# A change to a kernel

A Trainium2 kernel in raw Bass. Each change is traced through the code before it is run; then its result is given, and at the end why.

## The inputs

From the reference program:

~~~python
kernel_name = 'mk_perceiver_d1_seqx_r4_b5f8c8'
~~~

The reference program's inputs, by name, type and shape:

~~~text
x: float32 [64, 32, 256]
ctx_768: float32 [64, 257, 192]
L0_xattn_Wq: float32 [256, 256]
L0_xattn_bq: float32 [256]
L0_xattn_Wk: float32 [192, 256]
L0_xattn_bk: float32 [256]
L0_xattn_Wv: float32 [192, 256]
L0_xattn_bv: float32 [256]
L0_xattn_Wo: float32 [256, 256]
L0_xattn_bo: float32 [256]
L0_attn_W: float32 [256, 256]
L0_attn_proj: float32 [256]
L0_attn_concat_w: float32 [256, 512]
L0_attn_concat_b: float32 [256]
L0_ffn_Wg: float32 [8, 256]
L0_ffn_W1: float32 [8, 1024, 256]
L0_ffn_b1: float32 [8, 1024]
L0_ffn_Wo: float32 [256, 512]
L0_ffn_bo: float32 [256]
~~~

## The kernel

This version passes the check below. Parts that the changes do not touch are left out, as marked.

~~~python
from contextlib import ExitStack
import numpy as np
import concourse.bass as bass
from concourse import mybir
ALU = mybir.AluOpType
ACT = mybir.ActivationFunctionType
AX = mybir.AxisListType
F32 = mybir.dt.float32
F32R = mybir.dt.float32r
F16 = mybir.dt.float16
I32 = mybir.dt.int32
T, NQ, C, CK, NK = 64, 32, 256, 192, 257
# ... lines 13 to 15 left out
NTILE = NT // 128
# ... lines 17 to 19 left out
E, HF = 8, 512
# ... lines 21 to 33 left out
C_ONE = 498
# ... lines 35 to 37 left out
C_END = 659
# ... lines 39 to 67 left out
def build(nc, d, out, vx_d, w1_d, y_d, g_d):
    ctx = ExitStack()
    with ctx:
        def sem(name):
            return ctx.enter_context(nc.semaphore(name))
        S4 = ctx.enter_context(nc.psum_tensor("scores", [128, 4, 512], F32))
        B = [S4[:, i, :] for i in range(4)]
        B += [ctx.enter_context(nc.psum_tensor(f"bank{i}", [128, 512], F32)) for i in range(4, 8)]
        top = [0]
        def area(start, end):
            top[0] = [BASE + int(start * KB), BASE + int(end * KB)]
        def put(name, shape, dt=F32):
            size = 2 if dt == F16 else 4
            for n in shape[1:]:
                size *= n
            size = -(-size // 32) * 32
            at, end = top[0]
            assert at + size <= end, (name, at + size - end)
            top[0][0] += size
            return nc.alloc_sbuf_tensor_at(name, shape, dt, offset=at)
        area(0, 27)
        cst = put("cst", [128, C_END])
        xb = put("xb", [128, NTILE, C])
# ... lines 91 to 93 left out
        mv = put("mv", [128, NTILE, 2])
        rs = put("rs", [128, NTILE])
        epw = put("epw", [128, 2, NTILE])
        WgT = put("WgT", [128, 2, E])
        gl = put("gl", [128, NTILE, E])
        g8 = put("g8", [128, NTILE, E])
# ... lines 100 to 103 left out
        gs = put("gs", [128, 4, NTILE])
        cmb = put("cmb", [128, 2, NTILE])
# ... lines 106 to 154 left out
        s_cl = sem("s_cl")
# ... lines 156 to 204 left out
        uses = [(("t", 0, k), s_t0e, k + 1) for k in range(2)] + [(("q", 0, m), s_qe, m + 1) for m in range(2)]
# ... lines 206 to 224 left out
        with nc.Block() as block:
            @block.sync
            def _(sp):
# ... lines 228 to 232 left out
                sp.dma_start(cst[:, :], d["cst"]).then_inc(s_c, 16)
# ... lines 234 to 277 left out
                for j in range(3, NPAIR):
# ... lines 279 to 296 left out
                    if j == 22:
                        sp.wait_ge(s_t0, 8)
                        sp.dma_start(xb[0:64, :, :], xbd[0]).then_inc(s_xb, 16)
                        sp.dma_start(xb[64:128, :, :], xbd[1]).then_inc(s_xb, 16)
            @block.gpsimd
            def _(g):
                g.memset(epw[:, 0, :], EPS).then_inc(s_ep, 1)
                g.memset(epw[:, 1, :], -0.5).then_inc(s_ep, 1)
                g.memset(vx[:, :, :, 32:33], 1.0).then_inc(s_v1, 1)
                g.memset(Vs[:, :, :, :, 32:33], 1.0).then_inc(s_v1, 1)
                def rstd(c):
# ... lines 308 to 311 left out
                    g.tensor_tensor(rs[:, k], mv[:, k, 1], epw[:, 0, k], ALU.add).then_inc(s_ep, 1)
                    g.wait_ge(s_ep, 3 + c)
                    g.tensor_tensor(rs[:, k], rs[:, k], epw[:, 1, k], ALU.pow).then_inc(s_rs, 1)
                    g.wait_ge(s_rs, c + 1)
                def wlow(n, h):
# ... lines 317 to 319 left out
                    g.tensor_tensor(lo[:, c], wA[:, n % 2, c], hi[:, c].bitcast(F32), ALU.subtract).then_inc(s_wsd, 1)
                    g.wait_ge(s_wsd, 2 * n + h + 1)
                rstd(0)
                def split(j, n):
# ... lines 324 to 336 left out
                    else:
                        g.wait_ge(s_lo, 2 * j + 1)
                        g.tensor_tensor(hA[64:128, b, 1, :, :], cx[64:128, b, 1, :, :],
                                        hA[64:128, b, 1, :, :].bitcast(F32), ALU.subtract).then_inc(s_lo, 1)
# ... lines 341 to 372 left out
                for i in range(T + 2):
# ... lines 374 to 388 left out
                    if i % 2 and 0 <= q < 2 * E:
                        g.wait_ge(w_h, q + 1)
                        g.tensor_tensor(whl[q % 2][:, 1, :], wst[q % 2][:, :], whl[q % 2][:, 0, :].bitcast(F32),
                                        ALU.subtract).then_inc(w_l, 1)
# ... lines 393 to 400 left out
                    if 47 <= i < 47 + NTILE:
                        m = i - 47
                        g.tensor_tensor(xb[:, m, :], xb[:, m, :], base[:, :], ALU.add).then_inc(s_xbb, 1)
                        g.wait_ge(s_xbb, m + 1)
            @block.vector
            def _(v):
                def stats(c):
# ... lines 408 to 410 left out
                    for n in range(4 * c, 4 * c + 4):
                        v.wait_ge(s_st, n + 1)
                        v.bn_aggr(mv[:, n, :], st[:, n, :]).then_inc(s_mv, 1)
                def xnorm(c):
                    v.wait_ge(s_mv, 4 * c + 4)
                    v.wait_ge(s_rs, c + 1)
                    for n in range(4 * c, 4 * c + 4):
                        v.tensor_scalar(xa[:, n, :], xa[:, n, :], mv[:, n, 0:1], rs[:, n:n + 1],
                                        ALU.subtract, ALU.mult).then_inc(s_xn, 1)
                def qevac(c):
                    for m in range(2):
                        v.wait_ge(s_q, 2 * c + m + 1)
                        v.tensor_scalar(qT[:, m, 512 * c:512 * c + 512], held("q", c, m)[:, :], bcol[:, m:m + 1], 0.25,
                                        ALU.add, ALU.mult).then_inc(s_qe, 1)
# ... lines 425 to 430 left out
                v.tensor_tensor(wL[:, :, :], wA[:, :, :], wH[:, :, :].bitcast(F32), ALU.subtract).then_inc(s_wl, 1)
# ... lines 432 to 436 left out
                v.tensor_tensor(base[:, :], B[1][:, 0:C], bcc[:, 0, :], ALU.add).then_inc(s_basee, 1)
                def clip(i, p):
# ... lines 439 to 442 left out
                    v.tensor_scalar(Pm[:, i % 2, 2 * p:2 * p + 2, :], S4[:, 2 * p:2 * p + 2, 0:NK], -CLAMP, CLAMP,
                                    ALU.max, ALU.min).then_inc(s_cl, 1)
                def negmax(i, p):
                    v.wait_ge(s_cl, 2 * i + p + 1)
# ... lines 447 to 454 left out
                def total(i):
# ... lines 456 to 459 left out
                    v.tensor_tensor(Os[:, i % 2, :, :].rearrange("p a b -> p (a b)"), pO[:, 0:4 * VC],
                                    tm[:, i % 2, :, :].rearrange("p a b -> p (a b)"), ALU.add).then_inc(s_oa, 1)
                def recip(i):
                    v.wait_ge(s_oa, i + 1)
                    v.reciprocal(rc[:, i % 2, :], Os[:, i % 2, :, 32]).then_inc(s_rc, 1)
# ... lines 465 to 468 left out
                def bias_rows():
# ... lines 470 to 473 left out
                    v.tensor_tensor(bt[:, :], bcc[:, 1, :], bR[:, 0:C].bitcast(F32), ALU.subtract).then_inc(s_br, 1)
# ... lines 475 to 478 left out
                    v.scalar_tensor_tensor(out=bR[:, 0:C], in0=bt[:, :], scalar=ident[:, 1:2],
                                           in1=bR[:, C:2 * C].bitcast(F32), op0=ALU.mult, op1=ALU.add).then_inc(s_br, 1)
# ... lines 481 to 505 left out
            def _(a):
# ... lines 507 to 570 left out
            def _(t):
                t.wait_ge(s_c, 48)
                def take(*key):
                    n = spot[key]
                    if n >= 3:
                        _, s, val = uses[n - 3]
                        t.wait_ge(s, val)
                    return B[4 + n % 3]
# ... lines 579 to 612 left out
                def scores(i):
                    t.wait_ge(s_qb, i + 1)
                    t.wait_ge(s_ke, 2 * i + 2)
                    if i:
                        t.wait_ge(s_cl, 2 * i)
                    for g in range(4):
                        r = slice(32 * g, 32 * g + 32)
                        for m in range(2):
                            mm = t.matmul(B[g][64 * m:64 * m + 64, 0:NKP], QF[r, i % 2, m, :], kT[r, i % 2, m, :],
                                          start=True, stop=True, skip_group_check=True)
                        if g % 2:
                            mm.then_inc(s_s, 1)
                def transp(i, p):
                    b = take("p", i, p)
# ... lines 627 to 632 left out
                def weigh(i):
# ... lines 634 to 638 left out
                    first = True
                    for p in range(2):
                        t.wait_ge(s_pte[p], i + 1)
                        for gg in range(2):
                            g = 2 * p + gg
                            for c in range(2):
                                for h in range(2):
                                    r = slice(64 * h, 64 * h + 64)
                                    mm = t.matmul(pO[r, VC * g:VC * g + VC], PT[:, i % 2, p, 2 * gg + c, r],
                                                  Vs[:, i % 4, c, 4 * h + g, :], start=first, stop=(c == 1),
# ... lines 649 to 658 stand in the diff
                                      start=True, stop=True, skip_group_check=True)
                    return mm
                qturn(0)
                qproj(0)
                t.wait_ge(s_w, 16 * 6)
                t.wait_ge(s_w3, 16 * 5)
                for k in range(2):
                    K = 128 - 64 * k
                    mm = t.matmul(B[0][0:T, 0:C], c256[0:K, k, :], wA[0:K, k, C:2 * C], start=(k == 0), stop=(k == 1))
                mm.then_inc(s_vx, 1)
                for k in range(2):
                    mm = t.matmul(B[1][:, 0:C], bcol[:, 4 + k:5 + k].broadcast_to([128, 128]), Wo[:, k, :],
# ... lines 671 to 701 left out
        xn = put("xn", [128, 4, C])
# ... lines 703 to 708 left out
        yn = put("yn", [128, 4, C])
        gh = put("gh", [128, 2, 512])
        nb = put("nb", [128, 2, NTILE])
        u_y = sem("u_y")
        u_x = sem("u_x")
        u_st = sem("u_st")
        u_mv = sem("u_mv")
        u_r = sem("u_r")
        u_rs = sem("u_rs")
        u_xn = sem("u_xn")
# ... lines 719 to 734 left out
        u_o = sem("u_o")
        u_z = sem("u_z")
# ... lines 737 to 740 left out
        f_mv = sem("f_mv")
        f_r = sem("f_r")
        f_rs = sem("f_rs")
        f_yn = sem("f_yn")
        f_yd = sem("f_yd")
        f_t = sem("f_t")
        f_hi = sem("f_hi")
        f_g = sem("f_g")
# ... lines 749 to 761 stand in the diff
                uses += [(("h", c, m), u_he, 2 * c + m + 1) for m in range(2)]
            if k < 4:
# ... lines 764 to 782 stand in the diff
                sp.wait_ge(s_ote, T)
                def load_expert(e):
# ... lines 785 to 791 stand in the diff
                    sp.wait_ge(w_s[p], 128)
                for e in range(5):
                    load_expert(e)
                sp.wait_ge(u_y, 8)
                load_expert(5)
                for c in range(3):
                    store_y(c)
                sp.wait_ge(u_o, 8)
# ... lines 800 to 806 stand in the diff
                t.wait_ge(s_w2, 48)
                t.wait_ge(s_wsd, 6)
                t.wait_ge(s_br, 5)
                def take(*key):
                    n = place[key]
                    if n >= 8:
                        _, s, val = uses[n - 8]
                        t.wait_ge(s, val)
                    return B[n % 8]
                def attended(c):
                    for h in range(2):
                        b = take("y", c, h)
                        for jj in range(2):
                            j = 4 * c + 2 * h + jj
                            for m in range(2):
                                mm = t.matmul(b[:, C * jj:C * jj + C], OT[:, m, 128 * j:128 * j + 128], Wo[:, m, :],
                                              start=(m == 0), stop=(m == 1))
                        mm.then_inc(u_y, 1)
                def hidden(c):
                    t.wait_ge(u_tl, 2 * c + 2)
                    for m in range(2):
                        b = take("h", c, m)
                        e = 0
                        for h in range(2):
                            s = slice(128 * m, 128 * m + 128)
                            for w, x in ((0, xTh), (1, xTh), (0, xTl)):
                                mm = t.matmul(b[:, :], WaR[:, w, h, s], x[:, c % 2, h, :], start=(e == 0), stop=(e == 5))
                                e += 1
                        mm.then_inc(u_h, 1)
                def turned(c):
# ... lines 837 to 843 stand in the diff
                    b = take("s", c)
                    for h in range(2):
                        t.wait_ge(u_he, 2 * c + h + 1)
                        for r in range(2):
                            mm = t.matmul(b[64 * r:64 * r + 64, 0:256].rearrange("p (j s) -> p j s", s=64),
                                          bcol[:, 6 + h:7 + h].broadcast_to([128, 64]),
                                          hp[:, h, :].rearrange("p (j r s) -> p j r s", r=2, s=64)[:, :, r, :],
                                          start=(h == 0), stop=(h == 1), skip_group_check=True)
                    mm.then_inc(u_sc, 1)
                def products(c):
                    for h in range(2):
                        b = take("Y", c, h)
                        e = 0
                        for jj in range(2):
                            s = slice(256 * h + 128 * jj, 256 * h + 128 * jj + 128)
                            for i in range(2):
                                for x, w in ((xTh, 0), (xTh, 1), (xTl, 0)):
                                    mm = t.matmul(b[:, C * jj:C * jj + C], x[:, c % 2, i, s], WcR[:, w, i, C:2 * C],
                                                  start=(e == 0), stop=(e == 11), skip_group_check=True)
                                    e += 1
                        mm.then_inc(u_yp, 1)
                def direct(c):
                    for h in range(2):
                        b = take("ay", c, h)
                        t.matmul(b[:, :], oneR[:, :], bR[:, :], start=True, stop=False, skip_group_check=True)
                        for jj in range(2):
                            s = slice(256 * h + 128 * jj, 256 * h + 128 * jj + 128)
                            for i in range(2):
# ... lines 872 to 883 stand in the diff
                        b = bank("ay", c, h)
                        for jj in range(2):
                            j = 2 * h + jj
# ... lines 887 to 907 stand in the diff
                        hidden(c)
                    if k < 4:
# ... lines 910 to 923 stand in the diff
                def link(ins):
                    cnt[0] += 1
                    ins.then_inc(u_ch, 1)
                    v.wait_ge(u_ch, cnt[0])
                def bc(ap):
                    return ap.unsqueeze(2).broadcast_to([128, 4, E])
                def first(c):
                    for h in range(2):
                        v.wait_ge(u_y, 2 * c + h + 1)
                        j = 4 * c + 2 * h
                        v.tensor_tensor(xb[:, j:j + 2, :], bank("y", c, h)[:, :].rearrange("p (a c) -> p a c", a=2),
                                        xb[:, j:j + 2, :], ALU.add).then_inc(u_x, 1)
                    for j in range(4):
                        v.wait_ge(u_x, 2 * c + j // 2 + 1)
                        v.bn_stats(st[:, 4 * c + j, :], xb[:, 4 * c + j, :]).then_inc(u_st, 1)
                    for j in range(4 * c, 4 * c + 4):
                        v.wait_ge(u_st, j + 1)
                        v.bn_aggr(mv[:, j, :], st[:, j, :]).then_inc(u_mv, 1)
                def lowered(c):
                    if c >= 2:
                        v.wait_ge(u_o, 2 * (c - 1))
                    for h in range(2):
# ... lines 946 to 953 stand in the diff
                    v.wait_ge(u_sc, c + 1)
                    if c:
                        v.wait_ge(u_a, 2 * c)
                    v.tensor_tensor(L[:, :, :], bank("s", c)[:, 0:256].rearrange("p (j s) -> p j s", s=64),
                                    cst[:, C_MN:C_MN + 64].unsqueeze(1).broadcast_to([128, 4, 64]), ALU.add
                                    ).then_inc(u_l, 1)
                    v.wait_ge(u_l, c + 1)
                    v.tensor_reduce(sm[:, 0, :], L[:, :, :], AX.X, ALU.max, negate=True).then_inc(u_nm, 1)
                def weighted(c):
                    v.wait_ge(u_ex, 4 * c + 4)
                    link(v.reciprocal(sm[:, 2, :], sm[:, 1, :]))
# ... lines 965 to 967 left out
                    for h in range(2):
                        r = slice(64 * h, 64 * h + 64)
                        v.tensor_tensor(Ab[r, :, 64 * h:64 * h + 64], L[r, :, :],
                                        sm[r, 2, :].unsqueeze(2).broadcast_to([64, 4, 64]), ALU.mult).then_inc(u_a, 1)
                def third(c):
                    v.wait_ge(u_b2, c + 1)
                    for h in range(2):
                        v.wait_ge(u_z, 2 * c + h + 1)
                        j = 4 * c + 2 * h
                        v.scalar_tensor_tensor(out=xb[:, j:j + 2, :],
                                               in0=zs[:, h, :].rearrange("p (a c) -> p a c", a=2), scalar=m01,
                                               in1=xb[:, j:j + 2, :], op0=ALU.mult, op1=ALU.add).then_inc(u_x3, 1)
                    for j in range(4 * c, 4 * c + 4):
                        v.wait_ge(u_x3, j // 2 + 1)
                        v.bn_stats(st[:, j, :], xb[:, j, :]).then_inc(f_st, 1)
                    for j in range(4 * c, 4 * c + 4):
                        v.wait_ge(f_st, j + 1)
                        v.bn_aggr(mv[:, j, :], st[:, j, :]).then_inc(f_mv, 1)
                def gate(c):
                    k = slice(4 * c, 4 * c + 4)
                    v.wait_ge(f_g, c + 1)
# ... lines 989 to 1002 stand in the diff
                        v.wait_ge(f_gt, 8 * c + j - 4 * c + 1)
                        v.max_index(gi[:, j, :], g8[:, j, :], gl[:, j, :]).then_inc(f_gt, 1)
                    v.wait_ge(f_gt, 8 * c + 8)
                    link(v.tensor_copy(gs[:, 0:2, k], gi[:, k, 0:2].rearrange("p n a -> p a n")))
                    iot = cst[:, C_IOTA:C_IOTA + 8].unsqueeze(1).broadcast_to([128, 4, E])
                    v.tensor_tensor(oh[:, 0, k, :], iot, bc(gs[:, 0, k]), ALU.is_equal)
                    link(v.tensor_tensor(oh[:, 1, k, :], iot, bc(gs[:, 1, k]), ALU.is_equal))
                    link(v.tensor_tensor(Mk[:, k, :], oh[:, 0, k, :], oh[:, 1, k, :], ALU.add))
# ... lines 1011 to 1029 stand in the diff
                        lowered(k)
                    if 0 <= k - 1 < 4:
                        masked(k - 1)
                    if k < 4:
# ... lines 1034 to 1043 stand in the diff
                g.memset(Ab[:, :, :], 0.0).then_inc(u_az, 1)
                def scales(n, c, moments, step, done):
# ... lines 1046 to 1062 stand in the diff
                def normed(c):
                    a.wait_ge(u_rs, c + 1)
# ... lines 1065 to 1071 stand in the diff
                def final_norm(c):
                    a.wait_ge(f_rs, c + 1)
# ... lines 1074 to 1080 stand in the diff
                def squashed(c):
                    for m in range(2):
                        a.wait_ge(u_h, 2 * c + m + 1)
                        if c:
                            a.wait_ge(u_sc, c)
                        a.activation(hp[:, m, :], bank("h", c, m)[:, :], ACT.Tanh).then_inc(u_he, 1)
                def highs(c):
                    if c >= 2:
                        a.wait_ge(u_o, 2 * (c - 1))
                    for h in range(2):
                        a.wait_ge(u_t, 2 * c + h + 1)
                        a.activation(xTh[:, c % 2, h, :], bank("t", c, h)[:, :], ACT.Copy).then_inc(u_te, 1)
                def exps(c):
# ... lines 1094 to 1096 left out
                    for j in range(4):
                        a.activation(L[:, j, :], L[:, j, :], ACT.Exp, bias=sm[:, 0, j:j + 1],
                                     accum_out=sm[:, 1, j:j + 1]).then_inc(u_ex, 1)
                def values(c):
                    for h in range(2):
                        a.wait_ge(u_yp, 2 * c + h + 1)
                        if c:
                            a.wait_ge(u_o, 2 * c)
                        a.activation(Yv[:, 2 * h:2 * h + 2, :].rearrange("p a c -> p (a c)"), bank("Y", c, h)[:, :], ACT.Copy
                                     ).then_inc(u_ye, 1)
                def weights(c):
                    a.wait_ge(u_at, c + 1)
                    if c:
                        a.wait_ge(u_o, 2 * c)
                    a.activation(AT[:, :, :].rearrange("p j n -> p (j n)"), bank("at", c)[:, :], ACT.Copy
                                 ).then_inc(u_ate, 1)
                def outs(c):
                    for h in range(2):
                        a.wait_ge(u_o, 2 * c + h + 1)
                        if c:
# ... lines 1117 to 1138 stand in the diff
                        exps(k - 1)
# ... lines 1140 to 1150 stand in the diff
        xl = put("xl", [128, 2, 2, 128], F32R)
        WoT = put("WoT", [128, 4, C])
        area(167, 207.75)
        bb = put("bb", [128, E, 1024])
        keep4 = top[0][0]
        th = put("th", [128, E, 16])
        ps = put("ps", [128, NTILE, E])
        te = put("te", [128, 40, E])
        A16 = put("A16", [128, 4, 128], F16)
        B16 = put("B16", [128, 32, 40], F16)
        top[0][0] = keep4
        sg = put("sg", [128, 2, 512])
        gg = put("gg", [128, 2, 512])
        area(22.375, 23.875)
        rq = put("rq", [128, 2, 2, NTILE], I32)
        rf = put("rf", [128, 2, 2, NTILE])
        ew = put("ew", [1, 2, 40], I32)
        i16 = put("i16", [128, 128], F16)
        area(26.3125, 27)
        ti = put("ti", [128, E])
        tj = put("tj", [128, 3, E])
        pf = put("pf", [128, 2, NTILE])
        pi = put("pi", [128, 2, NTILE], I32)
        tf = put("tf", [128, 40])
        inv = put("inv", [128, 40], I32)
        area(27, 60)
# ... lines 1177 to 1214 left out
        with nc.Block() as block:
            @block.sync
            def _(sp):
# ... lines 1218 to 1231 left out
            def _(g):
# ... lines 1233 to 1239 left out
                g.wait_ge(f_yd, 64)
# ... lines 1241 to 1256 left out
            def glu(v, i):
                w = v.value_load(ew[0:1, 1, i:i + 1], min_val=0, max_val=(E - 1) * 1024)
                bf = bb[:, :, :].rearrange("p e n -> p (e n)")
                if i < E and i % 2 == 0:
# ... lines 1261 to 1264 left out
                v.tensor_tensor(sg[:, i % 2, :], ab(i)[1][:, :], bf[:, bass.DynSlice(w + 512, 512)], ALU.add
# ... lines 1266 to 1269 left out
                v.tensor_tensor(gg[:, i % 2, :], ab(i)[0][:, :], bf[:, bass.DynSlice(w, 512)], ALU.add
# ... lines 1271 to 1273 left out
                v.tensor_tensor(gg[:, i % 2, :], gg[:, i % 2, :], sg[:, i % 2, :], ALU.mult).then_inc(e_g, 1)
            def final(v, j):
# ... lines 1276 to 1278 left out
                v.tensor_tensor(fo[:, j % 4, :], B[4 + j % 4][:, 0:C], xb[:, j, :], ALU.add).then_inc(c_f, 1)
            @block.vector
            def _(v):
                cnt = [0]
                def link(ins):
                    cnt[0] += 1
                    ins.then_inc(r_c, 1)
# ... lines 1286 to 1291 stand in the diff
                                     cst[:, C_TH:C_TH + 16].unsqueeze(1).broadcast_to([128, E, 16]), ALU.is_gt))
                link(v.tensor_reduce(ti[:, :], th[:, :, :], AX.X, ALU.add))
                link(v.tensor_copy(tj[:, 0, :], ti[:, :]))
                a, b = 0, 1
                for s in (1, 2, 4):
                    v.tensor_copy(tj[:, b, 0:s], tj[:, a, 0:s]).then_inc(r_c, 1)
                    cnt[0] += 1
                    link(v.tensor_tensor(tj[:, b, s:E], tj[:, a, s:E], tj[:, a, 0:E - s], ALU.add))
                    a, b = b, a
                incl = tj[:, a, :]
                link(v.tensor_tensor(tj[:, 2, :], incl, ti[:, :], ALU.subtract))
                link(v.tensor_scalar(tj[:, 2, :], tj[:, 2, :], 128.0, None, ALU.mult))
                link(v.tensor_tensor(ps[:, :, :], B[0][:, 0:128].rearrange("p (n e) -> p n e", e=E),
                                     tj[:, 2, :].unsqueeze(1).broadcast_to([128, NTILE, E]), ALU.add))
                for k in range(2):
                    link(v.tensor_tensor(oh[:, k, :, :], oh[:, k, :, :], ps[:, :, :], ALU.mult))
                    link(v.tensor_reduce(pf[:, k, :], oh[:, k, :, :], AX.X, ALU.add))
                link(v.tensor_copy(pi[:, :, :], pf[:, :, :]))
                v.tensor_scalar(rq[:, 0, :, :], pi[:, :, :], 127, None, ALU.bitwise_and).then_inc(r_c, 1)
                cnt[0] += 1
                link(v.tensor_scalar(rq[:, 1, :, :], pi[:, :, :], 7, None, ALU.logical_shift_right))
                v.tensor_copy(rf[:, :, :, :], rq[:, :, :, :]).then_inc(r_f, 1)
                v.wait_ge(r_f, 1)
                for k in range(2):
                    v.tensor_tensor(choice_rows(k), i16[:, 0:40].unsqueeze(1).broadcast_to([128, NTILE, 40]),
                                    rf[:, 1, k, :].unsqueeze(2).broadcast_to([128, NTILE, 40]), ALU.is_equal
                                    ).then_inc(r_B0, 1)
                for n in range(32):
# ... lines 1320 to 1322 left out
                    v.tensor_scalar(A16[:, n % 4, :], i16[:, :], rf[:, 0, k, j:j + 1], None, ALU.is_equal
                                    ).then_inc(r_A, 1)
                link(v.tensor_tensor(te[:, :, :], cst[:, C_I128:C_I128 + 40].unsqueeze(2).broadcast_to([128, 40, E]),
                                     incl.unsqueeze(1).broadcast_to([128, 40, E]), ALU.is_ge))
                link(v.tensor_reduce(tf[:, :], te[:, :, :], AX.X, ALU.add))
                link(v.tensor_scalar(tf[:, :], tf[:, :], float(E - 1), None, ALU.min))
                v.tensor_scalar(ew[:, 0, :], tf[0:1, :], 4096.0, None, ALU.mult).then_inc(r_ew, 1)
# ... lines 1330 to 1335 stand in the diff
                    v.tensor_tensor(xl[:, i % 2, :, :].rearrange("p k n -> p (k n)"), tb(i)[:, 0:C],
                                    xh[:, i % 2, :, :].rearrange("p k n -> p (k n)").bitcast(F32), ALU.subtract
                                    ).then_inc(e_lo, 1)
                    if i:
                        glu(v, i - 1)
                    if i >= 2 and i - 2 < NTILE:
                        n = i - 2
                        v.scalar_tensor_tensor(out=xb[:, n, :], in0=bcc[:, 2, :], scalar=gs[:, 0, n:n + 1],
                                               in1=xb[:, n, :], op0=ALU.mult, op1=ALU.add).then_inc(r_b3, 1)
                glu(v, NS - 1)
                v.wait_ge(r_b3, NTILE)
                for j in range(NTILE):
# ... lines 1348 to 1350 left out
                    v.tensor_scalar(zc[:, j % 2, :], cg[:, j % 4, 0, :], cmb[:, 0, j:j + 1], None, ALU.mult
                                    ).then_inc(c_m, 1)
                    v.wait_ge(c_m, j + 1)
                    v.scalar_tensor_tensor(out=zc[:, j % 2, :], in0=cg[:, j % 4, 1, :], scalar=cmb[:, 1, j:j + 1],
                                           in1=zc[:, j % 2, :], op0=ALU.mult, op1=ALU.add).then_inc(c_z, 1)
# ... lines 1356 to 1360 left out
            def _(a):
                def high(i):
                    a.wait_ge(e_t, i + 1)
                    if i >= 2:
# ... lines 1365 to 1370 stand in the diff
                        high(i + 1)
                    a.wait_ge(e_ad, 2 * i + 1)
                    a.activation(sg[:, i % 2, :], sg[:, i % 2, :], ACT.Sigmoid).then_inc(e_sg, 1)
                for j in range(NTILE):
# ... lines 1375 to 1377 left out
                    a.activation(zT[:, j % 2, :], B[j % 2][:, :], ACT.Copy).then_inc(c_te, 1)
            @block.tensor
            def _(t):
                t.wait_ge(u_cum, NTILE)
                M = Mk[:, :, :].rearrange("p n e -> p (n e)")
                t.matmul(B[0][:, 0:128], cst[:, C_U:C_U + 128], M, start=True, stop=False, skip_group_check=True)
                t.matmul(B[0][:, 0:128], cst[:, C_ONE:C_ONE + 128], cum[:, 0:NTILE, :].rearrange("p n e -> p (n e)"),
# ... lines 1385 to 1398 stand in the diff
                        t.wait_ge(e_lo, i - 1)
                    for k in range(2):
                        mm = t.transpose(tb(i)[:, 128 * k:128 * k + 128], Xg[:, i % 3, 128 * k:128 * k + 128], ident)
                    mm.then_inc(e_t, 1)
                turn(0)
                for i in range(NS):
                    if i + 1 < NS:
                        turn(i + 1)
                    w = t.value_load(ew[0:1, 0, i:i + 1], min_val=0, max_val=(E - 1) * 4096)
# ... lines 1408 to 1419 left out
                def back(j):
# ... lines 1421 to 1423 left out
                    for m in range(4):
                        mm = t.transpose(B[j % 2][:, 128 * m:128 * m + 128], zc[:, j % 2, 128 * m:128 * m + 128], ident)
# ... lines 1426 to 1479 left out
~~~

## The check

Each version is built for the chip and then run in the instruction-level simulator with its race detector on. The run must end, and the outputs must be finite and agree with the reference within bounds. A version can fail by a data race, a semaphore race, a deadlock, NaN or inf, wrong values, a read of memory that it has not written, or a refusal by the build. The simulator fills memory that was never written with NaN and refuses most reads of bytes that still belong to an earlier tile. The race detector takes semaphore waits and drains, with what follows from them, as order. Queue order serves between TensorE's matmuls and transposes, except in the row-tile case below; on another engine it does not order a compute instruction's write after an earlier compute instruction's read, whatever the distance. It also counts as data races, when nothing orders them, two engines on one PSUM bank and 32-partition quadrant, reads included; two matmuls from different row tiles of one tiling mode into one bank and quadrant; and two Pool instructions in which different Q7 cores both read or both write the same 16 partitions, the cores being counted from each operand's start partition. A wait on an engine's compute instruction covers its earlier compute instructions. Most reads of SBUF or PSUM bytes last written under another tensor's name are refused, padding included.

## Change 1, to the kernel above

~~~diff
--- before.py
+++ after.py
@@ -649,10 +649,18 @@
                                                   skip_group_check=True)
                                 first = False
                     return mm
+                def busy(n):
+                    for _ in range(n):
+                        t.matmul(B[0][:, :], cst[:, C_ONE:C_ONE + 128], cst[:, 0:512], start=True, stop=True,
+                                 skip_group_check=True)
                 def gather(i):
+                    if i == T - 1:
+                        t.wait_ge(s_cl, 2 * T)
+                        busy(1)
                     t.wait_ge(s_m, i + 1)
                     if i == T - 1:
                         t.wait_ge(s_ote, i)
+                        busy(1)
                     for hh in range(2):
                         mm = t.matmul(pO[64 * hh:64 * hh + 64, 256:320],
                                       Mb[:, i % 2, hh, :, :].rearrange("p g c -> p (g c)"), R2[:, hh, :],
@@ -749,13 +757,16 @@
         f_gl = sem("f_gl")
         f_gs = sem("f_gs")
         f_ge = sem("f_ge")
+        f_yv = sem("f_yv")
+        f_hv = sem("f_hv")
+        u_xv = sem("u_xv")
         f_gt = sem("f_gt")
         w_r = sem("w_r")
         w_b = [sem(f"w_b{e}") for e in range(4)]
         w_o = sem("w_o")
         m01 = cst[:, C_M01:C_M01 + 1]
         m10 = cst[:, C_M01 + 1:C_M01 + 2]
-        uses = [(("y", 0, h), u_x, h + 1) for h in range(2)]
+        uses = [(("y", c, h), u_x, 2 * c + h + 1) for c in range(2) for h in range(2)]
         for k in range(6):
             c = k - 1
             if 0 <= c < 4:
@@ -764,19 +775,24 @@
                 uses += [(("t", k, h), u_tl, 2 * k + h + 1) for h in range(2)]
             if 0 <= c < 4:
                 uses += [(("s", c), u_l, c + 1)]
-            if k + 1 < 4:
-                uses += [(("y", k + 1, h), u_x, 2 * (k + 1) + h + 1) for h in range(2)]
+            if k + 2 < 4:
+                uses += [(("y", k + 2, h), u_x, 2 * (k + 2) + h + 1) for h in range(2)]
             if 0 <= c < 4:
                 uses += [(("Y", c, h), u_ye, 2 * c + h + 1) for h in range(2)]
                 uses += [(("ay", c, h), u_z, 2 * c + h + 1) for h in range(2)]
+            if k == 5:
+                uses += [(("idle",), u_o, 8)]
+            if 0 <= k - 2 < 4:
+                uses += [(("t3", k - 2, h), f_hi, 2 * (k - 2) + h + 1) for h in range(2)]
+            if 0 <= c < 4:
                 uses += [(("at", c), u_ate, c + 1)]
-            c = k - 2
-            if 0 <= c < 4:
-                uses += [(("t3", c, h), f_hi, 2 * c + h + 1) for h in range(2)]
-                uses += [(("g", c), f_gl, c + 1)]
+            if 0 <= k - 2 < 4:
+                uses += [(("g", k - 2), f_gl, k - 1)]
         place = {u[0]: n for n, u in enumerate(uses)}
         def bank(*key):
             return B[place[key] % 8]
+        def on_scalar(c):
+            return 4 * c + 2
         with nc.Block() as block:
             @block.sync
             def _(sp):
@@ -785,7 +801,9 @@
                     sp.dma_start(W1[:, 4096 * e:4096 * e + 4096].bitcast(F32), w1_d[e].rearrange("p a k n -> p (a k n)")
                                  ).then_inc(w_r, 16)
                 def store_y(c):
-                    sp.wait_ge(f_yn, 4 * c + 4)
+                    sp.wait_ge(f_yn, min(4 * c + 4, 14))
+                    if c == 3:
+                        sp.wait_ge(f_yv, 2)
                     sp.dma_start(y_d.rearrange("(n p) c -> p n c", p=128)[:, 4 * c:4 * c + 4, :], yn[:, :, :]
                                  ).then_inc(f_yd, 16)
                 for p in range(2):
@@ -800,7 +818,6 @@
                 load_expert(6)
                 load_expert(7)
                 store_y(3)
-                sp.wait_ge(f_yd, 64)
             @block.tensor
             def _(t):
                 t.wait_ge(s_ote, T)
@@ -837,7 +854,10 @@
                     for h in range(2):
                         b = take("t", c, h)
                         for j in range(4):
-                            t.wait_ge(u_xn, 4 * c + j + 1)
+                            if c == 0 and j < 2:
+                                t.wait_ge(u_xv, j + 1)
+                            else:
+                                t.wait_ge(u_xn, 4 * c + j - 1)
                             mm = t.transpose(b[:, 128 * j:128 * j + 128], xn[:, j, 128 * h:128 * h + 128], ident)
                         mm.then_inc(u_t, 1)
                 def logits(c):
@@ -872,12 +892,13 @@
                                 for x, w in ((xTh, 0), (xTh, 1), (xTl, 0)):
                                     t.matmul(b[:, C * jj:C * jj + C], x[:, c % 2, i, s], WcR[:, w, i, 0:C],
                                              start=False, stop=False, skip_group_check=True)
-                def mixed(c):
+                def crossed(c):
                     b = take("at", c)
                     t.wait_ge(u_a, 2 * c + 2)
                     for j in range(4):
                         mm = t.transpose(b[:, 128 * j:128 * j + 128], Ab[:, j, :], ident)
                     mm.then_inc(u_at, 1)
+                def mixed(c):
                     t.wait_ge(u_ate, c + 1)
                     t.wait_ge(u_ye, 2 * c + 2)
                     for h in range(2):
@@ -887,21 +908,35 @@
                             mm = t.matmul(b[:, C * jj:C * jj + C], AT[:, j, :], Yv[:, j, :],
                                           start=False, stop=(jj == 1), skip_group_check=True)
                         mm.then_inc(u_o, 1)
-                def gated(c):
+                def lifted(c):
                     for h in range(2):
                         b = take("t3", c, h)
                         for j in range(4):
-                            t.wait_ge(f_yn, 4 * c + j + 1)
+                            if c == 3 and j < 2:
+                                t.wait_ge(f_yv, j + 1)
+                            else:
+                                t.wait_ge(f_yn, 4 * c + j + 1 - 2 * (c == 3))
                             mm = t.transpose(b[:, 128 * j:128 * j + 128], yn[:, j, 128 * h:128 * h + 128], ident)
                         mm.then_inc(f_t, 1)
+                def gated(c):
                     b = take("g", c)
-                    t.wait_ge(f_hi, 2 * c + 2)
+                    if c < 3:
+                        t.wait_ge(f_hi, 2 * c + 2)
+                    else:
+                        t.wait_ge(f_hi, 7)
+                        t.wait_ge(f_hv, 1)
                     for j in range(4):
                         for h in range(2):
                             mm = t.matmul(b[:, E * j:E * j + E], gh[:, h, 128 * j:128 * j + 128], WgT[:, h, :],
                                           start=(h == 0), stop=(h == 1))
                     mm.then_inc(f_g, 1)
+                def busy(n):
+                    b = take("idle")
+                    for _ in range(n):
+                        t.matmul(b[:, :], cst[:, C_ONE:C_ONE + 128], cst[:, 0:512], start=True, stop=True,
+                                 skip_group_check=True)
                 attended(0)
+                attended(1)
                 for k in range(6):
                     c = k - 1
                     if 0 <= c < 4:
@@ -910,14 +945,24 @@
                         turned(k)
                     if 0 <= c < 4:
                         logits(c)
-                    if k + 1 < 4:
-                        attended(k + 1)
+                    if k + 2 < 4:
+                        attended(k + 2)
                     if 0 <= c < 4:
                         products(c)
                         direct(c)
-                        mixed(c)
+                    if k == 5:
+                        t.wait_ge(u_z, 8)
+                        busy(2)
+                        t.wait_ge(f_mv, 16)
+                        busy(2)
+                    if 0 <= k - 2 < 4:
+                        lifted(k - 2)
+                    if 0 <= c < 4:
+                        crossed(c)
                     if 0 <= k - 2 < 4:
                         gated(k - 2)
+                    if 0 <= c < 4:
+                        mixed(c)
             @block.vector
             def _(v):
                 cnt = [0]
@@ -946,8 +991,26 @@
                         v.wait_ge(u_te, 2 * c + h + 1)
                         v.tensor_tensor(xTl[:, c % 2, h, :], bank("t", c, h)[:, :], xTh[:, c % 2, h, :].bitcast(F32),
                                         ALU.subtract).then_inc(u_tl, 1)
+                def normed():
+                    v.wait_ge(u_r, 2)
+                    for j in range(2):
+                        v.tensor_scalar(xn[:, j, :], xb[:, j, :], mv[:, j, 0:1], rs[:, j:j + 1],
+                                        ALU.subtract, ALU.mult).then_inc(u_xv, 1)
+                def final_norm():
+                    v.wait_ge(f_t, 6)
+                    v.wait_ge(f_yd, 48)
+                    v.wait_ge(f_r, 11)
+                    for j in range(2):
+                        v.tensor_scalar(yn[:, j, :], xb[:, 12 + j, :], mv[:, 12 + j, 0:1], rs[:, 12 + j:13 + j],
+                                        ALU.subtract, ALU.mult).then_inc(f_yv, 1)
+                def gate_in():
+                    v.wait_ge(f_t, 8)
+                    v.wait_ge(f_g, 3)
+                    v.tensor_copy(gh[:, 1, :], bank("t3", 3, 1)[:, :]).then_inc(f_hv, 1)
                 def kept(c):
-                    v.wait_ge(u_xn, 4 * c + 4)
+                    if c == 0:
+                        v.wait_ge(u_xv, 2)
+                    v.wait_ge(u_xn, on_scalar(c))
                     v.scalar_tensor_tensor(out=xb[:, 4 * c:4 * c + 4, :], in0=xn[:, :, :], scalar=m10,
                                            in1=xb[:, 4 * c:4 * c + 4, :], op0=ALU.mult, op1=ALU.add).then_inc(u_b2, 1)
                 def masked(c):
@@ -989,14 +1052,6 @@
                     v.tensor_copy(gl[:, k, :], bank("g", c)[:, 0:4 * E].rearrange("p (n e) -> p n e", e=E)
                                   ).then_inc(f_gl, 1)
                     v.wait_ge(f_gl, c + 1)
-                    link(v.tensor_reduce(gs[:, 0, k], gl[:, k, :], AX.X, ALU.max))
-                    v.tensor_tensor(gl[:, k, :], gl[:, k, :], bc(gs[:, 0, k]), ALU.subtract).then_inc(f_gs, 1)
-                def choose(c):
-                    k = slice(4 * c, 4 * c + 4)
-                    v.wait_ge(f_ge, c + 1)
-                    link(v.tensor_reduce(gs[:, 1, k], gl[:, k, :], AX.X, ALU.add))
-                    link(v.reciprocal(gs[:, 2, k], gs[:, 1, k]))
-                    link(v.tensor_tensor(gl[:, k, :], gl[:, k, :], bc(gs[:, 2, k]), ALU.mult))
                     for j in range(4 * c, 4 * c + 4):
                         v.max(g8[:, j, :], gl[:, j, :]).then_inc(f_gt, 1)
                     for j in range(4 * c, 4 * c + 4):
@@ -1011,19 +1066,14 @@
                     for j in range(4 * c, 4 * c + 4):
                         v.tensor_tensor(cum[:, j + 1, :], cum[:, j, :], Mk[:, j, :], ALU.add).then_inc(u_cum, 1)
                         v.wait_ge(u_cum, j + 1)
-                    link(v.tensor_tensor(gs[:, 2, k], g8[:, k, 0], g8[:, k, 1], ALU.add))
-                    link(v.tensor_scalar(gs[:, 2, k], gs[:, 2, k], 1e-9, None, ALU.add))
-                    link(v.reciprocal(gs[:, 3, k], gs[:, 2, k]))
-                    link(v.tensor_tensor(cmb[:, :, k], g8[:, k, 0:2].rearrange("p n a -> p a n"),
-                                         gs[:, 3, k].unsqueeze(1).broadcast_to([128, 2, 4]), ALU.mult))
                 v.wait_ge(s_ote, T)
                 v.wait_ge(s_w2, 48)
                 v.wait_ge(s_xbb, NTILE)
                 link(v.memset(cum[:, 0, :], 0.0))
                 first(0)
-                for k in range(7):
-                    if 0 <= k - 3 < 4:
-                        gate(k - 3)
+                normed()
+                first(1)
+                for k in range(6):
                     if 0 <= k - 2 < 4:
                         third(k - 2)
                     if k < 4:
@@ -1034,10 +1084,13 @@
                         kept(k)
                     if 0 <= k - 1 < 4:
                         weighted(k - 1)
-                    if k + 1 < 4:
-                        first(k + 1)
-                    if 0 <= k - 3 < 4:
-                        choose(k - 3)
+                    if k + 2 < 4:
+                        first(k + 2)
+                    if k == 5:
+                        final_norm()
+                        gate_in()
+                    if 0 <= k - 2 < 4:
+                        gate(k - 2)
             @block.gpsimd
             def _(g):
                 g.wait_ge(s_ote, T)
@@ -1046,17 +1099,18 @@
                     k = slice(4 * c, 4 * c + 4)
                     g.wait_ge(moments, 4 * c + 4)
                     g.tensor_tensor(rs[:, k], mv[:, k, 1], epw[:, 0, k], ALU.add).then_inc(step, 1)
+                    g.wait_ge(step, 3 * c + 1)
+                    g.tensor_tensor(rs[:, k], rs[:, k], epw[:, 1, k], ALU.pow).then_inc(step, 1)
                     g.tensor_scalar(nb[:, n, k], mv[:, k, 0], -1.0, 1.0, ALU.mult, ALU.mult).then_inc(step, 1)
-                    g.wait_ge(step, 3 * c + 2)
-                    g.tensor_tensor(rs[:, k], rs[:, k], epw[:, 1, k], ALU.pow).then_inc(step, 1)
                     g.wait_ge(step, 3 * c + 3)
                     g.tensor_tensor(nb[:, n, k], nb[:, n, k], rs[:, k], ALU.mult).then_inc(done, 1)
                 scales(0, 0, u_mv, u_r, u_rs)
+                scales(0, 1, u_mv, u_r, u_rs)
                 for k in range(6):
                     if 0 <= k - 2 < 4:
                         scales(1, k - 2, f_mv, f_r, f_rs)
-                    if k + 1 < 4:
-                        scales(0, k + 1, u_mv, u_r, u_rs)
+                    if k + 2 < 4:
+                        scales(0, k + 2, u_mv, u_r, u_rs)
             @block.scalar
             def _(a):
                 a.wait_ge(s_ote, T)
@@ -1065,7 +1119,7 @@
                     if c:
                         a.wait_ge(u_t, 2 * c)
                         a.wait_ge(u_b2, c)
-                    for j in range(4):
+                    for j in range(2 * (c == 0), 4):
                         n = 4 * c + j
                         a.activation(xn[:, j, :], xb[:, n, :], ACT.Identity, bias=nb[:, 0, n:n + 1],
                                      scale=rs[:, n:n + 1]).then_inc(u_xn, 1)
@@ -1074,7 +1128,7 @@
                     if c:
                         a.wait_ge(f_t, 2 * c)
                         a.wait_ge(f_yd, 16 * c)
-                    for j in range(4):
+                    for j in range(2 * (c == 3), 4):
                         n = 4 * c + j
                         a.activation(yn[:, j, :], xb[:, n, :], ACT.Identity, bias=nb[:, 1, n:n + 1],
                                      scale=rs[:, n:n + 1]).then_inc(f_yn, 1)
@@ -1117,22 +1171,17 @@
                             a.wait_ge(u_x3, 2 * (c - 1) + h + 1)
                         a.activation(zs[:, h, :], bank("ay", c, h)[:, :], ACT.Tanh).then_inc(u_z, 1)
                 def gate_in(c):
-                    for h in range(2):
+                    for h in range(2 - (c == 3)):
                         a.wait_ge(f_t, 2 * c + h + 1)
                         if c:
                             a.wait_ge(f_g, c)
                         a.activation(gh[:, h, :], bank("t3", c, h)[:, :], ACT.Copy).then_inc(f_hi, 1)
-                def gate_exp(c):
-                    a.wait_ge(f_gs, c + 1)
-                    a.activation(gl[:, 4 * c:4 * c + 4, :], gl[:, 4 * c:4 * c + 4, :], ACT.Exp).then_inc(f_ge, 1)
                 normed(0)
-                for k in range(7):
+                for k in range(6):
                     if 0 <= k - 1 < 4:
                         squashed(k - 1)
                     if k < 4:
                         highs(k)
-                    if 0 <= k - 3 < 4:
-                        gate_exp(k - 3)
                     if 0 <= k - 2 < 4:
                         final_norm(k - 2)
                     if 0 <= k - 1 < 4:
@@ -1140,11 +1189,11 @@
                         values(k - 1)
                     if k + 1 < 4:
                         normed(k + 1)
+                    if 0 <= k - 2 < 4:
+                        gate_in(k - 2)
                     if 0 <= k - 1 < 4:
                         weights(k - 1)
                         outs(k - 1)
-                    if 0 <= k - 2 < 4:
-                        gate_in(k - 2)
         area(155, 167)
         Xg = put("Xg", [128, 3, C])
         xh = put("xh", [128, 2, 2, 128], F32R)
@@ -1286,6 +1335,9 @@
                     v.wait_ge(r_c, cnt[0])
                 v.wait_ge(u_ch, 1)
                 v.tensor_copy(i16[:, :], cst[:, C_I128:C_I128 + 128]).then_inc(r_b, 1)
+                v.tensor_tensor(gs[:, 1, :], g8[:, :, 1], g8[:, :, 0], ALU.subtract).then_inc(f_gs, 1)
+                v.tensor_tensor(gl[:, :, :], gl[:, :, :], g8[:, :, 0].unsqueeze(2).broadcast_to([128, NTILE, E]),
+                                ALU.subtract).then_inc(f_gs, 1)
                 v.wait_ge(r_p, 1)
                 link(v.tensor_copy(ti[:, :], B[0][:, 128:136]))
                 link(v.tensor_tensor(th[:, :, :], ti[:, :].unsqueeze(2).broadcast_to([128, E, 16]),
@@ -1330,6 +1382,15 @@
                 v.tensor_scalar(ew[:, 1, :], tf[0:1, :], 1024.0, None, ALU.mult).then_inc(r_ew, 1)
                 v.wait_ge(r_i, 32)
                 v.tensor_copy(inv[:, :], B[1][:, 0:40]).then_inc(r_iv, 1)
+                v.wait_ge(f_ge, 2)
+                link(v.tensor_reduce(gs[:, 2, :], gl[:, :, :], AX.X, ALU.add))
+                link(v.reciprocal(gs[:, 0, :], gs[:, 2, :]))
+                link(v.tensor_tensor(gs[:, 1, :], gs[:, 1, :], gs[:, 0, :], ALU.mult))
+                link(v.tensor_tensor(gs[:, 2, :], gs[:, 0, :], gs[:, 1, :], ALU.add))
+                link(v.tensor_scalar(gs[:, 2, :], gs[:, 2, :], 1e-9, None, ALU.add))
+                link(v.reciprocal(gs[:, 3, :], gs[:, 2, :]))
+                link(v.tensor_tensor(cmb[:, :, :], gs[:, 0:2, :],
+                                     gs[:, 3, :].unsqueeze(1).broadcast_to([128, 2, NTILE]), ALU.mult))
                 link(v.tensor_tensor(gs[:, 0, :], cmb[:, 0, :], cmb[:, 1, :], ALU.add))
                 for i in range(NS):
                     v.wait_ge(e_hi, i + 1)
@@ -1365,6 +1426,9 @@
                         a.wait_ge(e_h, 2 * (i - 1))
                     a.activation(xh[:, i % 2, :, :].rearrange("p k n -> p (k n)"), tb(i)[:, 0:C], ACT.Copy
                                  ).then_inc(e_hi, 1)
+                a.wait_ge(f_gs, 2)
+                a.activation(gs[:, 1, :], gs[:, 1, :], ACT.Exp).then_inc(f_ge, 1)
+                a.activation(gl[:, :, :], gl[:, :, :], ACT.Exp).then_inc(f_ge, 1)
                 high(0)
                 for i in range(NS):
                     if i + 1 < NS:
@@ -1385,14 +1449,23 @@
                          start=False, stop=True, skip_group_check=True)
                 t.matmul(B[0][:, 128:136], cst[:, C_ONE:C_ONE + 128], cum[:, NTILE, :], start=True, stop=True,
                          skip_group_check=True).then_inc(r_p, 1)
+                def busy(n, width=512):
+                    for _ in range(n):
+                        t.matmul(B[7][:, 0:width], cst[:, C_ONE:C_ONE + 128], cst[:, 0:width], start=True, stop=True,
+                                 skip_group_check=True)
+                busy(5)
                 for n in range(32):
                     t.wait_ge(r_A, n + 1)
                     t.wait_ge(r_B1, n // NTILE + 1)
                     t.matmul(B[1][:, 0:40], A16[:, n % 4, :], B16[:, n, :], start=(n == 0), stop=(n == 31)
                              ).then_inc(r_i, 1)
+                    if n % 4 == 3:
+                        busy(1, 256)
                 t.wait_ge(r_ew, 2)
+                busy(1)
                 t.wait_ge(w_r, 128)
                 t.wait_ge(r_iv, 1)
+                busy(4)
                 def turn(i):
                     t.wait_ge(e_x[i % 3], 16 * (i // 3 + 1))
                     if i >= 2:
~~~

### Trace

1. The hunks in order.
- `gather`: at i = T-1 it waits `s_cl` 2T and writes B[0] through `busy`, twice in all.
- New semaphores are `f_yv`, `f_hv` and `u_xv`. `uses` is reordered with an `idle` entry, and `on_scalar` is added.
- `store_y`: new counts, and the final `f_yd` 64 wait is removed.
- TensorE: `turned` gets new waits, `mixed` is split into `crossed` and `mixed`, `gated` into `lifted` and `gated`. `busy` writes the idle bank, and `attended` runs one chunk earlier.
- VectorE: `normed`, `final_norm` and `gate_in` are added. The softmax leaves `gate`, and `choose` goes.
- Pool: the order inside `scales` changes and it runs one chunk earlier.
- ScalarE: shorter loops, `gate_exp` removed, `gate_in` moved.
- Last block: the softmax now works on `g8`, `gl`, `gs` and `cmb`, with Exp on ScalarE and `busy` matmuls on B[7].

2. `busy` in the first block. Does a clip still read B[0]? `t.wait_ge(s_cl, 2 * T)` covers both clips of all 64 iterations. `cst[:, 0:512]` and columns 498 to 626 lie inside the 659 columns. The matmul uses the full array with legal operands. The position of `gather(63)` relative to `scores(63)` is left out.

3. Bank list. Indices: y00..y11 0-3, t0 4-5, y2 6-7; h0 8-9, t1 10-11, s0 12, y3 13-14, Y0 15-16, ay0 17-18, at0 19. Chunk 1: h 20-21, t2 22-23, s 24, Y 25-26, ay 27-28, t3_0 29-30, at 31, g0 32. Chunk 2 ends at g1 45, and chunk 3 holds h 46-47, s 48, Y 49-50, ay 51-52, t3_2 53-54, at 55, g2 56. Then idle 57, t3_3 58-59, g3 60. The take order in the TensorE loop is the same.

4. Can a take block for ever? y30 (13) waits t01, `u_tl` 2, and y31 (14) waits y20, `u_x` 5, from `first(2)` at k = 0. h11 (21) waits `u_x` 7, from `first(3)` at vector k = 1. ay20 (40) waits g0, `f_gl` 1, from `gate(0)` at k = 2, whose `f_g` comes before `mixed(1)`. t3_2 (53) waits `f_gl` 2. The idle take waits `u_ye` 7, and g3 waits `u_z` 8. Every producer is earlier in the dependency chain. `f_hi` 8 is never reached, but index 59 has no successor at 67. No cycle appears.

5. Split norms. `u_xn` totals 2 after chunk 0, then 4c+2. `turned` waits 4c+j-1, which is 1 and 2 for j = 2 and 3 and then 3 for c = 1. Pool counts are add 3c+1, pow 3c+2, nb 3c+3, so `u_r` 2 and `f_r` 11 are the pow results. Before the second statistics overwrite `mv`, `kept(0)` waits `u_xv` 2 and `u_xn` 2.

6. Chunk 3 of `yn`. Vector writes slots 0 and 1 after `f_t` 6 and `f_yd` 48. Scalar writes slots 2 and 3, raising `f_yn` to 14. `lifted(3)` waits `f_yv` 1, 2 and `f_yn` 13, 14, and the store waits for both. `gate_in` on Vector waits `f_g` 3 before rewriting `gh[:, 1, :]`. Bank 3 (index 59) is read there while Scalar reads bank 2. With the final `f_yd` wait gone, `g.wait_ge(f_yd, 64)` guards the gather. Whether anything reuses `yn` sooner depends on lines left out.

7. Softmax arithmetic. The top probability is 1/sum and the second is exp(g8[1]-g8[0])/sum. Their normalisation with 1e-9 matches the removed formula. `f_gs` reaches 2 and `f_ge` reaches 2, since the old increments are gone. Top-2 on raw logits keeps the order.

8. Lifetimes. `gl` and `g8` used to be dead in the last block. Do new tensors lie over them? `area(22.375, 23.875)` is bytes 22912 to 24448 inside `area(0, 27)`. In the first area, `cst` takes 2656 bytes and `xb` 16384, ending at 19040. Lines 91 to 93 are not printed. Of the names used, `st` (16 × 6 floats, 384), `bcc` (3 × 256 floats, 3072) and an 8-column `bcol` (32) would give 22528. Then `mv` 128, `rs` 64, `epw` 128 and `WgT` 64 end at 22912, exactly 22.375 KiB.

9. From there `gl` is 22912-23424, `g8` 23424-23936, and a 512-byte `gi` ends at 24448, exactly 23.875 KiB. With `oh` 1024, `Mk` 512, `cum` 544, `gs` 256 and `cmb` 128 the end is 26912. The next overlay's start, 26.3125 KiB, is 26944, 32 bytes above that. Two independent boundaries agree, so the overlay appears to be built over `gl`, `g8` and `gi`.

10. The overlay gives `rq` 256 bytes (22912-23168), `rf` 256 (to 23424), `ew` 320 (to 23744) and `i16` 256 (23744-24000). `i16` covers the tail of `g8` from 23744, which is tile 10 onward, to 23936.

11. The new order on Vector is `v.tensor_copy(i16[:, :], ...)` first, then `v.tensor_tensor(gs[:, 1, :], g8[:, :, 1], g8[:, :, 0], ALU.subtract)`. Tiles 10 to 15 of `g8` were therefore last written under the name `i16`. The read is refused, and no wait could restore the logits.

12. Further on, `rq` and `rf` are written over `gl` before `v.tensor_reduce(gs[:, 2, :], gl[:, :, :], ...)` reads it. That is a second stale read. Scalar's Exp on `gl` is also unordered with the writes of `rq`, because Vector waits `f_ge` only afterwards. The missing wait between the `i16` copy and the `g8` read is a possible race on the same bytes.

13. `busy` in the last block writes B[7] only, before any `turn`, and stands before, between and after the matmuls into B[1]. TensorE queue order serves there.

14. Ranking: the stale read of `g8` behind the `i16` copy comes first and holds on every schedule. The stale read of `gl` and the race with Exp come later. The inference rests on unprinted placements, but the byte sums meet both overlay edges. The forecast is a refused read of bytes that belong to another tensor.

Verdict before the run: it reads memory that it has not written, or goes out of bounds (chance of passing: 7 in 100).

### Result

The version read memory that it had not written, or went out of bounds.

~~~text
RuntimeError: Attempt to read data for sbuf tensor g8_59 (id: 16) accessed memory that's potentially conflicting with
  - i16_10208 (line 87, 
~~~

## Trying a fix

Step 11 found this: `g8_59` (id 16) is read under `i16_10208`; line 87, where the message is cut, is the allocation in `put`. Step 12 adds `gl` under `rq` and `rf`. The repair finishes those reads before the overlays; reordering needs no unprinted free memory.

~~~diff
--- before.py
+++ after.py
@@ -1335,8 +1335,9 @@
                     v.wait_ge(r_c, cnt[0])
                 v.wait_ge(u_ch, 1)
-                v.tensor_copy(i16[:, :], cst[:, C_I128:C_I128 + 128]).then_inc(r_b, 1)
                 v.tensor_tensor(gs[:, 1, :], g8[:, :, 1], g8[:, :, 0], ALU.subtract).then_inc(f_gs, 1)
                 v.tensor_tensor(gl[:, :, :], gl[:, :, :], g8[:, :, 0].unsqueeze(2).broadcast_to([128, NTILE, E]),
                                 ALU.subtract).then_inc(f_gs, 1)
+                v.wait_ge(f_gs, 2)
+                v.tensor_copy(i16[:, :], cst[:, C_I128:C_I128 + 128]).then_inc(r_b, 1)
                 v.wait_ge(r_p, 1)
                 link(v.tensor_copy(ti[:, :], B[0][:, 128:136]))
@@ -1360,4 +1361,6 @@
                     link(v.tensor_reduce(pf[:, k, :], oh[:, k, :, :], AX.X, ALU.add))
                 link(v.tensor_copy(pi[:, :, :], pf[:, :, :]))
+                v.wait_ge(f_ge, 2)
+                link(v.tensor_reduce(gs[:, 2, :], gl[:, :, :], AX.X, ALU.add))
                 v.tensor_scalar(rq[:, 0, :, :], pi[:, :, :], 127, None, ALU.bitwise_and).then_inc(r_c, 1)
                 cnt[0] += 1
@@ -1383,6 +1386,4 @@
                 v.wait_ge(r_i, 32)
                 v.tensor_copy(inv[:, :], B[1][:, 0:40]).then_inc(r_iv, 1)
-                v.wait_ge(f_ge, 2)
-                link(v.tensor_reduce(gs[:, 2, :], gl[:, :, :], AX.X, ALU.add))
                 link(v.reciprocal(gs[:, 0, :], gs[:, 2, :]))
                 link(v.tensor_tensor(gs[:, 1, :], gs[:, 1, :], gs[:, 0, :], ALU.mult))
~~~

Both reads of `g8` complete before `i16` is written, and both Exps and the sum over `gl` complete before `rq` and `rf` are. Scalar waits only for `f_gs` 2, so the earlier `f_ge` wait closes no cycle. No byte moves, and each `link` keeps its own count. The remaining risk is a second fault hidden so far, likeliest around the removed `f_yd` wait or in the bank reordering. Chance of passing: 84 in 100.

The patched version passed the check.

The pass confirms that finishing the `g8` and `gl` reads before the overlays is enough; it tests neither move alone, and the patched version was not run on a chip. This cures the fault. It gives up an overlap: the `i16` copy waits for both subtractions, and the writes of `rq` wait for both Exps and the sum. The softmax stays in the last block.

## Why change 1 failed

The deciding rule is the check's: most reads of SBUF or PSUM bytes last written under another tensor's name are refused. In the kernel before the change the same layout was safe, because `choose`, in the block before, had finished with `gl` and `g8`.

A chip would be harmed too. By program order `rq` and `rf` replace all 512 bytes of `gl` before the `tensor_reduce` that sums it, and `i16` replaces logits. This was not run on a chip.

The trace in hindsight. The forecast before the run was right, and by the true cause. Steps 8 to 11 decided it. Steps 8 and 9 rested on left-out placements, with `st`, `bcc`, `bcol`, `gi`, `oh`, `Mk` and `cum` sized by inference; the message confirms the `i16` overlap with `g8`. Step 12's stale read of `gl` and its race with Exp were not reached in the failing run. The patched version closes both by order, since the Exps and the sum end before `rq` is written. Steps 4 to 6, on bank order and the split norms, are borne out by the patched version, which keeps that code.

To carry over. When a change moves the last read of a tensor into a later block, compare its byte range with every tensor placed at a fixed `area` that is written up to and in that block, and check which of those writes come before the read.
